# A change to a kernel

A Trainium2 kernel in Tile for eight cores. Each change is traced through the code before it is run; then its result is given, and at the end why.

## The inputs

From the reference program:

~~~python
kernel_name = 'mk_seq_postln_d2_jaxref_r4_ca66f6'
~~~

The reference program's inputs, by name, type and shape, before any split over the cores:

~~~text
L0_attn_x: bfloat16 [8, 1024, 256]
L0_attn_Wq: bfloat16 [256, 256]
L0_attn_bq: bfloat16 [256]
L0_attn_Wk: bfloat16 [256, 256]
L0_attn_bk: bfloat16 [256]
L0_attn_Wv: bfloat16 [256, 256]
L0_attn_bv: bfloat16 [256]
L0_attn_Wo: bfloat16 [256, 256]
L0_attn_bo: bfloat16 [256]
L0_ffn_controller: bfloat16 [256, 16, 4]
L0_ffn_f1: bfloat16 [256, 16, 4, 64]
L0_ffn_f2: bfloat16 [16, 4, 64, 256]
L0_ffn_bias: bfloat16 [16, 4, 64]
L1_attn_Wqkv: bfloat16 [768, 256]
L1_attn_Wproj: bfloat16 [256, 256]
L1_attn_bproj: bfloat16 [256]
L1_ffn_router_prob: bfloat16 [4, 512, 4]
L1_ffn_norm_w: bfloat16 [256]
L1_ffn_norm_b: bfloat16 [256]
L1_ffn_q_w: bfloat16 [256, 256]
L1_ffn_q_b: bfloat16 [256]
L1_ffn_k_w: bfloat16 [256, 256]
L1_ffn_k_b: bfloat16 [256]
L1_ffn_v_w: bfloat16 [256, 256]
L1_ffn_v_b: bfloat16 [256]
L1_ffn_o_w: bfloat16 [256, 256]
L1_ffn_o_b: bfloat16 [256]
~~~

## The kernel

This version passes the check below. Parts that the changes do not touch are left out, as marked.

~~~python
from contextlib import ExitStack
import numpy as np
import concourse.bass as bass
from concourse import mybir
F32 = mybir.dt.float32
F16 = mybir.dt.float16
BF16 = mybir.dt.bfloat16
I32 = mybir.dt.int32
F32R = mybir.dt.float32r
ACTF = mybir.ActivationFunctionType
ALU = mybir.AluOpType
AX = mybir.AxisListType
PSUM = bass.MemoryType.PSUM
GATHER = True
SAFE = False
MAN = {mybir.EngineType.PE}
DUP = 0
PEM = ()
WARM0 = 7
CHECK = True
FORCE = 0.0
PR1 = 1
JF2 = 0
JF1 = 0
DVM = (0,)
def input_shard_spec():
    return {"L0_attn_x": (("core_a", "core_b", "hbm"), None, None)}
def _tables():
    import ml_dtypes
    r = np.arange(32)
    f = 1.0 / 10000.0 ** ((r % 8) / 8.0)
    s = np.arange(1024)
# ... lines 33 to 35 left out
    rope = np.tile(rope, (4, 1)).astype(np.float32)
# ... lines 37 to 50 left out
    c16 = np.concatenate([ident, np.tile(early[:, None], (1, 4, 1)).reshape(128, 256)], 1).astype(np.float16)
    h2 = (p % 64 < 32).astype(np.float32)
    tie = np.tile(np.linspace(0.0, 1e-6, 16).astype(np.float32)[None], (128, 1))
# ... lines 54 to 57 left out
def kernel(tc, ins, outs):
# ... lines 59 to 64 left out
    V, S, G, T = nc.vector, nc.scalar, nc.gpsimd, nc.tensor
    SP = nc.sync
    with tc.tile_pool(name="const", bufs=1) as cp:
        x = cp.tile([128, 8, 256], BF16, name="x")
        xin = ins["L0_attn_x"][0].rearrange("(t p) d -> p t d", p=128)
        cb = cp.tile([128, 904], BF16, name="cb")
        raw = {}
        def load_w(name, ap_, eng):
            t = cp.tile([128, 2, 256], BF16, name="raw_" + name)
            eng.dma_start(t[:], ap_.rearrange("(c p) d -> p c d", p=128))
            raw[name] = t
        SP.dma_start(cb[:, 0:392], cb_d[:, 0:392])
# ... lines 77 to 81 left out
        rows = cp.tile([1, len(names), 256], BF16, name="rows")
        R = {}
        for i, n in enumerate(names):
            nc.gpsimd.dma_start(rows[0:1, i], ins[n][:].unsqueeze(0))
            R[n] = rows[0:1, i]
        cf = cp.tile([128, 534], F32, name="cf")
        SP.dma_start(cf[:, 0:22], cf_d[:, 0:22])
        rope = cp.tile([128, 1024], F32, name="rope")
        SP.dma_start(rope[:, 0:512], rope_d[:, 0:512])
        SP.dma_start(x[:, 4:8], xin[:, 4:8])
        c16t = cp.tile([128, 384], F16, name="c16t")
# ... lines 93 to 95 left out
        WT = {}
        def load_wT(name, ap_):
            r = ap_.shape[0]
            t = cp.tile([128, 2, r], BF16, name="T_" + name)
            for dc in range(2):
                SP.dma_start_transpose(out=t[:, dc], in_=ap_[:, dc * 128:(dc + 1) * 128])
            WT[name] = t
# ... lines 103 to 107 left out
        ctrl = cp.tile([128, 2, 2, 64], BF16, name="ctrl")
# ... lines 109 to 111 left out
        f1 = cp.tile([128, 2, 4096], BF16, name="f1")
        f1in = ins["L0_ffn_f1"].rearrange("(c p) n e f -> p c (n e f)", p=128)
        f2 = cp.tile([128, 32, 256], BF16, name="f2")
# ... lines 115 to 119 left out
        fb = cp.tile([32, 128], BF16, name="fb")
# ... lines 121 to 126 left out
        busy = cp.tile([128, 512], BF16, name="busy")
        V.memset(busy[:], 1.0)
        id16 = c16t[:, 0:128]
        cap = cp.tile([128, 256], BF16, name="cap")
        V.tensor_scalar(cap[:], cb[:, 392:648], -1.0, None, ALU.is_ge)
# ... lines 132 to 136 left out
        dupr = cp.tile([128, 128], F32R, name="dupr")
        V.tensor_copy(dupr[:], dup)
        ones = cp.tile([1, 512], BF16, name="ones")
        V.memset(ones[:], 1.0)
        ones32 = cp.tile([128, 32], BF16, name="ones32")
        V.memset(ones32[:], 1.0)
        shift0 = cp.tile([128, 1], F32, name="shift0")
        V.memset(shift0[:], 36.0)
        mh = cp.tile([128, 1], F32, name="mh")
# ... lines 146 to 148 left out
def _prep_and_run(env):
    class E:
        pass
    o = E()
    o.__dict__.update(env)
    o.prep = {}
    _body(o, SAFE, True)
    if CHECK:
        with o.tc.If(o.redo > 0):
            _body(o, True, False)
def _body(o, safe, first):
    tc, nc, ins, outs = o.tc, o.nc, o.ins, o.outs
    V, S, G, T, SP, cp = o.V, o.S, o.G, o.T, o.SP, o.cp
    R, WT, ident, id16, ones, bd, bd8 = o.R, o.WT, o.ident, o.id16, o.ones, o.bd, o.bd8
    x, rope, mh, prep = o.x, o.rope, o.mh, o.prep
    tag = "s" if safe else ""
    with (
        tc.tile_pool(name="act" + tag, bufs=1) as ap,
        tc.tile_pool(name="work" + tag, bufs=2) as wp,
        ExitStack() as es0,
        ExitStack() as es1,
        tc.tile_pool(name="ps_s" + tag, bufs=2, space=PSUM) as pss,
        tc.tile_pool(name="ps_m" + tag, bufs=2, space=PSUM) as psm,
    ):
        man = ExitStack()
        man.enter_context(tc.manual_schedule(engines=MAN))
        a0 = es0.enter_context(tc.tile_pool(name="act0" + tag, bufs=1))
        w0 = es0.enter_context(tc.tile_pool(name="work0" + tag, bufs=2))
        es00 = es0.enter_context(ExitStack())
        wa = es00.enter_context(tc.tile_pool(name="worka" + tag, bufs=2))
        def ps32(cols=512, tag="m"):
            return psm.tile([128, 512], F32, name=tag, tag=tag, bufs=2 if tag == "m" else 1)[:, 0:cols]
        def ps16(dt, tag="m"):
            return psm.tile([128, 1024], dt, name=tag, tag=tag, bufs=2 if tag == "m" else 1)
        def psS():
            return pss.tile([128, 2, 2, 256], F32, name="S", tag="S")
        def ps1S():
            return psS().rearrange("p a b q -> p a (b q)")[:, 0]
        def evac(out, in_, eng):
            if eng == "v":
                V.tensor_copy(out, in_)
            else:
                S.activation(out, in_, ACTF.Copy)
        def col(ps, row_ap):
            T.matmul(ps, lhsT=row_ap, rhs=ones[0:1, 0:1], start=True, stop=True)
        xT = a0.tile([128, 2, 1024], BF16, name="xT", tag="xT")
        def trans_tokens(dst, src, t0, n, idn, dt, eng, tag="m"):
            ps = ps16(dt, tag)
            pv = ps[:, 0:2 * n * 128].rearrange("p (d t e) -> p d t e", d=2, t=n)
            for i in range(n):
                for dc in range(2):
                    T.transpose(pv[:, dc, i], src[:, t0 + i, dc * 128:(dc + 1) * 128], idn)
            evac(dst[:, :, t0 * 128:(t0 + n) * 128].rearrange("p d (t e) -> p d t e", e=128), pv, eng)
        def transpose_perm(name):
            rw = o.raw[name]
            wt = cp.tile([128, 2, 16, 32], BF16, name="P_" + name)
            ps = ps16(BF16)
            pv = ps[:, 0:512].rearrange("p (d c e) -> p d c e", d=2, c=2)
            for dc in range(2):
                for c in range(2):
                    T.transpose(pv[:, dc, c], rw[:, c, dc * 128:(dc + 1) * 128], ident)
            src = ps[:, 0:512].rearrange("p (h i) -> p h i", i=16)
            dst = wt[:].rearrange("p d h i -> p (d h) i")
            V.tensor_copy(dst[:, :, 0:16], src)
            S.activation(dst[:, :, 16:24], src[:, :, 8:16], ACTF.Copy)
            S.activation(dst[:, :, 24:32], src[:, :, 0:8], ACTF.Copy)
            return wt
        def junk(ps, n):
            for _ in range(n):
                T.matmul(ps, lhsT=o.busy[:, 0:128], rhs=o.busy[:, 0:ps.shape[1]], start=True, stop=True)
        def warm(n):
            st = ps1S()
            for _ in range(n):
                T.matmul(st, lhsT=o.busy[:, 0:128], rhs=o.busy[:], start=True, stop=True)
        if first:
            warm(WARM0)
            prep["WkP"] = transpose_perm("Wk")
            bP = cp.tile([1, 2, 16, 32], BF16, name="bP")
            for i, n in enumerate(("L0_attn_bk", "L0_attn_bq")):
                bsrc = R[n].rearrange("a (h i) -> a h i", i=16)
                V.tensor_copy(bP[:, i, :, 0:16], bsrc)
                V.tensor_copy(bP[:, i, :, 16:24], bsrc[:, :, 8:16])
                V.tensor_copy(bP[:, i, :, 24:32], bsrc[:, :, 0:8])
        trans_tokens(xT, x, 0, 4, ident, BF16, "v")
        if first:
            prep["WqP"] = transpose_perm("Wq")
# ... lines 235 to 238 left out
            bqk = prep["bqk"] = cp.tile([128, 8], F32, name="bqk")
            V.tensor_copy(bqk[:], psb[:, 0:8])
        bqk, WkP, WqP = prep["bqk"], prep["WkP"], prep["WqP"]
        trans_tokens(xT, x, 4, 4, ident, BF16, "s")
        q_hat = a0.tile([128, 4, 1024], F32R, name="q_hat")
        k_hat = a0.tile([128, 4, 1024], F32R, name="k_hat")
        vaug = a0.tile([128, 8, 16, 17], F16, name="vaug")
        G.memset(vaug[:, :, :, 16:17], 1.0)
        kneg = a0.tile([128, 4], F32, name="kneg")
        xb = wa.tile([128, 8, 256], F32, name="xb", bufs=1)
        def proj_a(W, which, g, half, pool_path, ps):
# ... lines 250 to 253 left out
            ab = w0.tile([128, 512], F32R, name="ab", tag="ab", bufs=3)
            b = bqk[:, which * 4 + g:which * 4 + g + 1]
            if pool_path:
                qb = wa.tile([128, 512], F32, name="qb", bufs=2)
                S.activation(qb[:], ps, ACTF.Identity, bias=b)
                G.tensor_tensor(ab[:], qb[:], rope[:, sl], ALU.mult)
            else:
                V.scalar_tensor_tensor(ab[:], ps, b, rope[:, sl], ALU.add, ALU.mult)
            return sl, ab
        def proj_k(g, half, ps):
            sl, ab = proj_a(WkP, 0, g, half, False, ps)
            yield
            ps2 = ps32()
            T.matmul(ps2, lhsT=o.dupr[:], rhs=ab[:], start=True, stop=True)
            if half == 0 and safe:
                G.memset(kneg[:, g:g + 1], 0.0)
            elif half == 0:
                km = w0.tile([128, 1], F32, name="km", bufs=4)
                V.tensor_reduce(km[:], ps2, AX.X, ALU.max, apply_absolute_value=True)
                V.tensor_scalar(kneg[:, g:g + 1], km[:], o.nkeep, None, ALU.mult)
            S.activation(k_hat[:, g, sl], ps2, ACTF.Identity, bias=kneg[:, g:g + 1], scale=o.keep)
            yield
        def proj_q(g, half, ps):
            sl, ab = proj_a(WqP, 1, g, half, half == 0, ps)
            yield
            ps2 = ps32()
            T.matmul(ps2, lhsT=o.dupr[:], rhs=ab[:], start=True, stop=True)
            V.tensor_scalar(q_hat[:, g, sl], ps2, o.floor, None, ALU.max)
            if half == 0:
                V.tensor_tensor(q_hat[:, g, 0:64], q_hat[:, g, 0:64], o.early[:, g], ALU.mult)
            yield
        def project_v(t):
            ps = ps32(256)
            for dc in range(2):
                T.matmul(ps, lhsT=xT[:, dc, t * 128:(t + 1) * 128], rhs=WT["Wv"][:, dc, :], start=dc == 0, stop=dc == 1)
            evac(vaug[:, t, :, 0:16], ps.rearrange("p (h i) -> p h i", i=16), "s")
        def pipelined(jobs, lag):
            run = []
            for f in jobs:
                g = f()
                next(g)
                run.append(g)
                if len(run) > lag:
                    next(run.pop(0))
                yield
            for g in run:
                next(g)
            yield
        h0 = [ps1S, ps1S, lambda: ps32(tag="o"), lambda: ps32(tag="y")] * 2
        for _ in pipelined([(lambda g=g, f=f, i=i: f(g, 0, h0[2 * g + i]())) for g in range(4) for i, f in enumerate((proj_k, proj_q))], 2):
            pass
        def startup2():
            n = 0
            for _ in pipelined([(lambda g=g, f=f: f(g, 1, ps32(tag="o" if f is proj_k else "y"))) for g in range(4) for f in (proj_k, proj_q)], 2):
                if n % 2:
                    project_v(n // 2)
                yield
                n += 1
            for t in range(4, 8):
                project_v(t)
            if first:
# ... lines 315 to 317 left out
                bvc = cp.tile([128, 2], BF16, name="bvc")
                V.tensor_copy(bvc[:], psb2[:, 0:2])
                psr = ps32()
                for dc in range(2):
                    T.matmul(psr[0:1, 0:256], lhsT=bvc[:, dc:dc + 1], rhs=WT["Wo"][:, dc, :], start=dc == 0, stop=False)
                T.matmul(psr[0:1, 0:256], lhsT=ones[0:1, 0:1], rhs=R["L0_attn_bo"], start=False, stop=True)
                bo2 = prep["bo2"] = cp.tile([1, 256], F16, name="bo2")
                V.tensor_copy(bo2[:], psr[0:1, 0:256])
            psx = ps32(256)
            T.matmul(psx, lhsT=ones[0:1, 0:128], rhs=prep["bo2"][:], start=True, stop=True)
            for i in range(0, 8, 2):
                V.tensor_tensor(xb[:, i:i + 2], x[:, i:i + 2], psx.unsqueeze(1).to_broadcast([128, 2, 256]), ALU.add)
            yield
        def rsqrt_eps(out, var):
            t = wp.tile([128, 1], F32, name="lnv", bufs=4)
            G.tensor_scalar(t[:], var, 1e-5, None, ALU.add)
            G.tensor_tensor(out, t[:], mh[:], ALU.pow)
        def layernorm(pss_, outs_, eng="v", extras=None):
            n = len(pss_)
            st = wp.tile([128, n, 6], F32, name="st", tag="st%d" % n, bufs=3)
            mv = wp.tile([128, n, 2], F32, name="mv", tag="mv%d" % n, bufs=3)
            rs = wp.tile([128, n], F32, name="rs", tag="rs%d" % n, bufs=3)
            for i in range(n):
                V.bn_stats(st[:, i], pss_[i])
            for i in range(n):
                V.bn_aggr(mv[:, i], st[:, i])
            mhn = mh[:].to_broadcast([128, n])
            t = wp.tile([128, n], F32, name="lnv", tag="lnv%d" % n, bufs=3)
            V.tensor_scalar(t[:], mv[:, :, 1], 1e-5, None, ALU.add)
            G.tensor_tensor(rs[:], t[:], mhn, ALU.pow)
            if eng != "v":
                nb = wp.tile([128, n], F32, name="nb", tag="nb%d" % n, bufs=3)
                V.scalar_tensor_tensor(nb[:], mv[:, :, 0], -1.0, rs[:], ALU.mult, ALU.mult)
            for i in range(n):
                if eng == "v" or (eng == "b" and i % 2):
                    V.tensor_scalar(outs_[i], pss_[i], mv[:, i, 0:1], rs[:, i:i + 1], ALU.subtract, ALU.mult)
                else:
                    S.activation(outs_[i], pss_[i], ACTF.Identity, bias=nb[:, i:i + 1], scale=rs[:, i:i + 1])
            if extras is not None:
                v3 = wp.tile([128, 2, n], F32, name="v3", tag="v3%d" % n, bufs=3)
                V.tensor_tensor(v3[:, 0], rs[:], rs[:], ALU.mult)
                V.tensor_scalar(v3[:, 0], v3[:, 0], -1e-5, 1.0 + 1e-5, ALU.mult, ALU.add)
                G.tensor_tensor(v3[:, 1], v3[:, 0], mhn, ALU.pow)
                for i in range(n):
                    V.tensor_scalar(extras[i], outs_[i], v3[:, 1, i:i + 1], None, ALU.mult)
        x1 = a0.tile([128, 8, 256], F16, name="x1")
        Z0 = ap.tile([128, 8, 16], F32, name="Z0")
        zst = ap.tile([128, 2, 6], F32, name="zst")
        G.memset(zst[:], 1.0)
        def zstat(n, z):
            M = z.shape[0]
            V.tensor_reduce(zst[0:M, 0, n:n + 1], z, AX.XY if len(z.shape) > 2 else AX.X, ALU.max)
            V.tensor_reduce(zst[0:M, 1, n:n + 1], z, AX.XY if len(z.shape) > 2 else AX.X, ALU.min)
        recZ0 = ap.tile([128, 8, 16], F32, name="recZ0")
        Ptiles = {}
        nrow = wa.tile([128, 1024], BF16, name="nrow", bufs=1) if safe else None
        if safe:
            G.memset(nrow[:], 0.0)
        def row_max(i):
            k0 = max(i - 1, 0) * 128
            w = i * 128 + 128 - k0
            nm = wa.tile([128, 4, 4], F32, name="nm", bufs=2)
            for gp in range(2):
                for rp in range(2):
                    st = psS()
                    for ri in range(2):
                        T.matmul(st[:, ri, :, 0:w], lhsT=ident, rhs=o.mask2[:, :, 256 - w:256], start=True, stop=False)
                    for gi in range(2):
                        for ri in range(2):
                            r, g = 2 * rp + ri, 2 * gp + gi
                            T.matmul(st[:, ri, gi, 0:w], lhsT=q_hat[32 * r:32 * r + 32, g, i * 128:i * 128 + 128],
                                     rhs=k_hat[32 * r:32 * r + 32, g, k0:k0 + w], start=False, stop=gi == 1, tile_position=(32 * r, 0))
                    for ri in range(2):
                        V.tensor_reduce(nm[:, 2 * gp:2 * gp + 2, 2 * rp + ri], st[:, ri, :, 0:w], AX.X, ALU.max)
            nb = wa.tile([128, 16], BF16, name="nmb", bufs=2)
# ... lines 393 to 396 left out
        def scores(j):
            w = 256 if j < 7 else 128
            P = wa.tile([128, 2, 2, 2, 2, 256], BF16, name="P", bufs=3)
            Ptiles[j] = P
            yield from scores_(j, w, P)
# ... lines 402 to 433 left out
        def attn_out(i):
# ... lines 435 to 447 left out
            att = w0.tile([128, 16, 16], F16, name="att")
# ... lines 449 to 454 left out
            attT = wp.tile([128, 2, 128], F16, name="attT", bufs=2)
# ... lines 456 to 460 left out
            y = w0.tile([128, 256], F32, name="y0")
# ... lines 462 to 464 left out
        x2 = ap.tile([128, 8, 256], F16, name="x2")
        x2T = ap.tile([128, 2, 1024], F16, name="x2T")
        pTs, p32s = [], []
        x1Tt = []
        def router(half):
            if half == 0:
                x1Tt.append(a0.tile([128, 2, 1024], F16, name="x1T", tag="xT"))
                pTs.append(a0.tile([128, 1024], F16, name="pT"))
                p32s.append(a0.tile([128, 8, 128], F16, name="p32"))
# ... lines 474 to 481 left out
            L = w0.tile([128, 32, 16], F32, name="L", tag="ab", bufs=3)
            V.tensor_tensor(L[:], psl.rearrange("p (g t) -> p g t", t=16), o.tie.unsqueeze(1).to_broadcast([128, 32, 16]), ALU.add)
            mx = w0.tile([128, 32], F32, name="mx")
# ... lines 485 to 497 left out
        def pair(i):
            if i % 2 == 0:
                return [ps32(tag="o"), ps32(tag="y")]
            st = psS().rearrange("p a b q -> p a (b q)")
            return [st[:, 0], st[:, 1]]
# ... lines 503 to 515 left out
        def ffn(wf):
            pT = pTs[0]
            selT = wf.tile([128, 2, 64, 64], F16, name="selT", tag="big", bufs=2)
# ... lines 519 to 522 left out
            inner = wf.tile([128, 32, 64], F16, name="inner")
# ... lines 524 to 540 left out
            intT = wf.tile([128, 2, 64, 64], F16, name="intT", tag="big", bufs=2)
# ... lines 542 to 553 left out
            intN = wf.tile([128, 32, 256], F16, name="intN", tag="big", bufs=2)
            def ins_(c):
                pt = ps16(F16)
                for gq in range(4):
                    for dc in range(2):
                        gp = c * 4 + gq
                        T.transpose(pt[:, gq * 256 + dc * 128:gq * 256 + dc * 128 + 128],
                                    intT[:, dc, 2 * gp:2 * gp + 2].rearrange("p a e -> p (a e)"), id16)
                evac(intN[:, c * 4:c * 4 + 4].rearrange("p a b -> p (a b)"), pt[:], "v" if c % 2 == 0 else "s")
            def comb(t):
                py = ps32(tag="y" if t % 4 else "o").rearrange("p (t d) -> p t d", t=2)
                for k in range(2):
                    T.matmul(py[:, k], lhsT=ident, rhs=x1[:, t + k], start=k == 0, stop=False)
                for k in range(2):
                    for r in range(4):
                        T.matmul(py[32 * r:32 * r + 32, k], lhsT=pT[:, (t + k) * 128 + 32 * r:(t + k) * 128 + 32 * r + 32],
                                 rhs=intN[:, (t + k) * 4 + r], start=False, stop=k == 1, tile_position=(0, 32 * r))
                layernorm([py[:, 0], py[:, 1]], [x2[:, t], x2[:, t + 1]], "b")
            def x2t(t):
                trans_tokens(x2T, x2, t, 2, id16, F16, "v")
                l1_kv(t)
                l1_kv(t + 1)
            for f, i in ((ins_, 0), (ins_, 1), (ins_, 2), (comb, 0), (ins_, 3), (ins_, 4), (comb, 2), (ins_, 5), (x2t, 0), (ins_, 6), (comb, 4),
                         (ins_, 7), (x2t, 2), (comb, 6), (l1_q, 0), (x2t, 4), (x2t, 6), (l1_q, 1)):
                f(i)
            yield
        def segs(e):
            return [(0, 128), (1, 128)] if e == 0 else [(0, 256 >> e)]
        def prep1():
            psw = ps32()
            for i, n in enumerate(("L1_ffn_norm_w", "L1_ffn_norm_b")):
                for dc in range(2):
                    col(psw[:, i * 2 + dc:i * 2 + dc + 1], R[n][:, dc * 128:(dc + 1) * 128])
            wcol = cp.tile([128, 2], F32, name="wcol")
            V.tensor_copy(wcol[:], psw[:, 0:2])
            bm = cp.tile([128, 2, 4], BF16, name="bm")
# ... lines 590 to 593 left out
            for n in ("q_w", "k_w"):
                wd = prep[n] = cp.tile([128, 2, 8, 2, 32], F16, name="S_" + n)
# ... lines 596 to 598 left out
            wd = prep["v_w"] = cp.tile([128, 2, 256], F16, name="S_v_w")
            for dc in range(2):
                V.tensor_scalar(wd[:, dc], WT["v_w"][:, dc], wcol[:, dc:dc + 1], None, ALU.mult)
            yield
            psq = ps32()
            for i, n in enumerate(("q", "k")):
                for oc in range(2):
                    c = psq[:, i * 8 + oc * 4:i * 8 + oc * 4 + 4]
                    T.matmul(c, lhsT=R["L1_ffn_%s_b" % n][:, oc * 128:(oc + 1) * 128], rhs=ones[0:1, 0:4], start=True, stop=False)
                    for dc in range(2):
                        T.matmul(c, lhsT=WT[n + "_w"][:, dc, oc * 128:(oc + 1) * 128], rhs=bm[:, dc], start=False, stop=dc == 1)
            bcols = cp.tile([128, 2, 2, 4], F32, name="bcols")
            V.tensor_copy(bcols[:].rearrange("p a b c -> p (a b c)"), psq[:, 0:16])
            kc = cp.tile([128, 2, 4], F32, name="kc")
            V.tensor_tensor(kc[:], bcols[:, 1], bcols[:, 1, :, 0:1].to_broadcast([128, 2, 4]), ALU.subtract)
            psd = ps32()
            for i in range(2):
                T.matmul(psd[:, i * 8:i * 8 + 8], lhsT=o.dqm[:, 0, i], rhs=bcols[:, 0].rearrange("p a b -> p (a b)"), start=True, stop=True)
                T.matmul(psd[:, 16 + i * 8:24 + i * 8], lhsT=o.dqm[:, 1, i], rhs=kc[:].rearrange("p a b -> p (a b)"), start=True, stop=True)
            bqk2 = prep["bqk2"] = cp.tile([128, 2, 2, 2, 4], F32, name="bqk2")
            V.tensor_copy(bqk2[:].rearrange("p a b c d -> p (a b c d)"), psd[:, 0:32])
            yield
            vbr = prep["vbr"] = cp.tile([4, 256], F16, name="vbr")
            pv_ = ps32()
            T.matmul(pv_[0:4, 0:256], lhsT=ones[0:1, 0:4], rhs=R["L1_ffn_v_b"], start=True, stop=False)
            for dc in range(2):
                T.matmul(pv_[0:4, 0:256], lhsT=bm[:, dc], rhs=WT["v_w"][:, dc, :], start=False, stop=dc == 1)
            V.tensor_copy(vbr[:], pv_[0:4, 0:256])
            yield
        phiq = ap.tile([128, 2, 1024], F16, name="phiq")
        vv = ap.tile([128, 8, 2, 129], F16, name="vv")
        phik = ap.tile([128, 8, 256], F16, name="phik")
        G.memset(vv[:, :, :, 128:129], 1.0)
        def phi(out, ps, n):
            e = wp.tile([128, 512], F16, name="phie", bufs=3)
            S.activation(e[:, 0:n], ps, ACTF.Relu, scale=-1.0)
            S.activation(e[:, 0:n], e[:, 0:n], ACTF.Exp, scale=-1.0)
            V.scalar_tensor_tensor(out, ps, 0.0, e[:, 0:n], ALU.max, ALU.add)
        pkvs = []
        def l1_kv(t):
            ps = ps1S()
            for dc in range(2):
                T.matmul(ps, lhsT=x2T[:, dc, t * 128:(t + 1) * 128], rhs=WT["Wqkv"][:, dc, 256:768], start=dc == 0, stop=dc == 1)
            phi(phik[:, t], ps[:, 0:256], 256)
            evac(vv[:, t, :, 0:128], ps[:, 256:512].rearrange("p (c e) -> p c e", c=2), "v" if t % 2 else "s")
        def l1_sum():
            pkv = ps32(258, "o").rearrange("p (c e) -> p c e", c=2)
            for t in range(8):
                for cc in range(2):
                    T.matmul(pkv[:, cc], lhsT=phik[:, t, cc * 128:(cc + 1) * 128], rhs=vv[:, t, cc], start=t == 0 and cc == 0, stop=t == 7 and cc == 1)
            return pkv
        def l1_q(half):
            sl = slice(half * 512, half * 512 + 512)
            for cc in range(2):
                ps = ps32()
                for dc in range(2):
                    T.matmul(ps, lhsT=WT["Wqkv"][:, dc, cc * 128:(cc + 1) * 128], rhs=x2T[:, dc, sl], start=dc == 0, stop=dc == 1)
                phi(phiq[:, cc, sl], ps, 512)
        def adv(gen, n=1):
            for _ in range(n):
                next(gen, None)
        su, pr1 = startup2(), prep1()
        ro = router(0)
        if safe:
            adv(su, 99)
            for i in range(8):
                row_max(i)
        ao = [attn_out(i) for i in range(8)]
        for it in range(9):
            sc = scores(it) if it < 8 else iter(())
            for u in range(4):
                adv(sc)
                if it < 2:
                    adv(su, 2)
                if u == 0 and it >= 2:
                    adv(ao[it - 2])
                if u in (1, 2) and it >= 1:
                    adv(ao[it - 1])
                if u == 3 and it >= 2:
                    adv(ao[it - 2])
                if it >= 6 and u == 3:
                    adv(ro)
        adv(ao[7], 9)
        man.close()
        es00.close()
        with tc.tile_pool(name="workf" + tag, bufs=1, reuse_waits="tile") as wf:
            adv(router(1), 9)
            if first and PR1:
                adv(pr1, 9)
            ff = ffn(wf)
            adv(ff, 3)
            if first:
                adv(pr1, 9)
            adv(ff, 99)
        pkv = l1_sum()
        es0.close()
        a1 = es1.enter_context(tc.tile_pool(name="act1" + tag, bufs=1, reuse_waits="tile"))
        w1 = es1.enter_context(tc.tile_pool(name="work1" + tag, bufs=2, reuse_waits="tile"))
        kvb = a1.tile([128, 2, 136], F16, name="kvb")
# ... lines 698 to 700 left out
        x3 = a1.tile([128, 8, 256], F16, name="x3")
        xh = a1.tile([128, 8, 256], F16, name="xh")
        xhT = a1.tile([128, 2, 1024], F16, name="xhT")
        def l1_out():
            pd = ps32(128, "y").rearrange("p (t c e) -> p t c e", t=8, c=2)
            for t in range(8):
                for cc in range(2):
                    T.matmul(pd[:, t, cc], lhsT=phiq[:, cc, t * 128:(t + 1) * 128], rhs=kvb[:, cc, 128:136], start=True, stop=True)
            den = w1.tile([128, 8, 2, 8], F32, name="den", bufs=1)
            V.tensor_scalar(den[:], pd, 1e-6 / 1024.0, None, ALU.add)
            V.reciprocal(den[:], den[:])
            at = a1.tile([128, 8, 2, 8, 16], F16, name="at")
            attT = a1.tile([128, 8, 2, 128], F16, name="attT1")
            def s1(i):
                po = ps32().rearrange("p (t c e) -> p t c e", t=2, c=2)
                for k in range(2):
                    t = i + k
                    for cc in range(2):
                        T.matmul(po[:, k, cc], lhsT=phiq[:, cc, t * 128:(t + 1) * 128], rhs=kvb[:, cc, 0:128], start=True, stop=True)
                V.tensor_tensor(at[:, i:i + 2].rearrange("p t c h i -> p (t c h) i"), po.rearrange("p t c (h i) -> p (t c h) i", i=16),
                                den[:, i:i + 2].rearrange("p t c h -> p (t c h)").unsqueeze(2).to_broadcast([128, 32, 16]), ALU.mult)
            def s2(i):
                pt = ps16(F16, "o" if i % 4 else "y")[:, 0:512].rearrange("p (t d e) -> p t d e", t=2, d=2)
                for k in range(2):
                    af = at[:, i + k].rearrange("p c h i -> p (c h i)")
                    for dc in range(2):
                        T.transpose(pt[:, k, dc], af[:, dc * 128:(dc + 1) * 128], id16)
                evac(attT[:, i:i + 2], pt, "s")
            def s3(i):
                py = (psS()[:, 0] if i < 4 else ps32().rearrange("p (a q) -> p a q", a=2))
                for k in range(2):
                    t = i + k
                    T.matmul(py[:, k], lhsT=ident, rhs=x2[:, t], start=k == 0, stop=False)
                    T.matmul(py[:, k], lhsT=ones[0:1, 0:128], rhs=R["L1_attn_bproj"], start=False, stop=False)
                    for dc in range(2):
                        T.matmul(py[:, k], lhsT=attT[:, t, dc], rhs=WT["Wproj"][:, dc, :], start=False, stop=k == 1 and dc == 1)
                layernorm([py[:, 0], py[:, 1]], [x3[:, i], x3[:, i + 1]], "s", [xh[:, i], xh[:, i + 1]])
            def s4(i):
                trans_tokens(xhT, xh, i, 2, id16, F16, "s", "o" if i % 4 else "y")
            for f, i in ((s1, 0), (s1, 2), (s2, 0), (s1, 4), (s2, 2), (s3, 0), (s1, 6), (s2, 4), (s3, 2), (s2, 6), (s3, 4), (s3, 6),
                         (s4, 0), (s4, 2), (s4, 4), (s4, 6)):
                f(i)
        k2 = a1.tile([128, 4, 1024], F16, name="k2")
        q2 = a1.tile([128, 4, 1024], F16, name="q2")
        vf = a1.tile([128, 8, 256], F16, name="vf")
        kap = a1.tile([128, 4], F32, name="kap")
        kb = a1.tile([128, 4, 4], F32, name="kb")
        def qkv(e):
            sl = slice(e * 256, e * 256 + 256)
            sg = segs(e)
            def mm(ps, w, pr):
                for s, (dc, K) in enumerate(sg):
                    T.matmul(ps, lhsT=prep[w][0:K, dc, 2 * pr:2 * pr + 2].rearrange("p h d i -> p (h d i)"), rhs=xhT[0:K, dc, sl],
                             start=s == 0, stop=s == len(sg) - 1)
            for pr in range(4):
                oc, p = pr // 2, pr % 2
                ps = ps1S()[:, 0:256] if e == 0 and pr < 2 else ps32(256)
                mm(ps, "k_w", pr)
                if e == 0 and safe:
                    V.tensor_copy(kb[:, pr], prep["bqk2"][:, 1, p, oc])
                elif e == 0:
                    V.tensor_reduce(kap[:, pr:pr + 1], ps, AX.X, ALU.max, apply_absolute_value=True)
                    V.tensor_scalar(kap[:, pr:pr + 1], kap[:, pr:pr + 1], o.kf2, None, ALU.mult)
                    V.tensor_scalar(kb[:, pr], prep["bqk2"][:, 1, p, oc], kap[:, pr:pr + 1], None, ALU.add)
                if pr % 2:
                    V.tensor_scalar(k2[:, pr, sl], ps, o.keep2, kb[:, pr, e:e + 1], ALU.mult, ALU.add)
                else:
                    S.activation(k2[:, pr, sl], ps, ACTF.Identity, bias=kb[:, pr, e:e + 1], scale=o.keep2)
            for pr in range((4, 2, 1, 1)[e]):
                oc, p = pr // 2, pr % 2
                ps = ps32(256)
                mm(ps, "q_w", pr)
                V.tensor_scalar(q2[:, pr, sl], ps, prep["bqk2"][:, 0, p, oc, e:e + 1], o.floor2, ALU.add, ALU.max)
            for t in (2 * e, 2 * e + 1):
                ps = ps32(256)
                T.matmul(ps, lhsT=id16[0:4, e:e + 1].to_broadcast([4, 128]), rhs=prep["vbr"][:], start=True, stop=False)
                for s, (dc, K) in enumerate(sg):
                    T.matmul(ps, lhsT=xhT[0:K, dc, t * 128:(t + 1) * 128], rhs=prep["v_w"][0:K, dc, :], start=False, stop=s == len(sg) - 1)
                evac(vf[:, t], ps, "s" if t % 2 else "v")
        fin = a1.tile([128, 8, 256], BF16, name="fin")
        every = [a1.tile([128, 8, 512], BF16, name="every%d" % e) for e in range(4)] if GATHER else None
        flags = a1.tile([128, 8, 16], BF16, name="flags")
        flag = a1.tile([128, 16], BF16, name="flag")
        Z1 = a1.tile([128, 5, 256], F32, name="Z1")
        nrow1 = a1.tile([128, 1024], BF16, name="nrow1") if safe else None
        if safe:
            G.memset(nrow1[:], 0.0)
        def row_max1(t):
            e = t // 2
            nm = w1.tile([128, 8], F32, name="nm1")
            V.memset(nm[:], 0.0)
            for h in range(8 >> e):
                pr, ra = h // 2, h % 2
                st = psS().rearrange("p a b q -> p a (b q)")
                for half in range(2):
                    T.matmul(st[:, half], lhsT=q2[64 * ra:64 * ra + 64, pr, t * 128:t * 128 + 128],
                             rhs=k2[64 * ra:64 * ra + 64, pr, half * 512:half * 512 + 512], start=True, stop=True, tile_position=(64 * ra, 0))
                V.tensor_reduce(nm[:, h:h + 1], st, AX.XY, ALU.max)
            nb = w1.tile([128, 8], BF16, name="nmb1")
            V.tensor_scalar(nb[:], nm[:], -1.0, None, ALU.mult)
            ps = ps32(128)
            T.matmul(ps[0:8], lhsT=nb[:], rhs=ident, start=True, stop=True)
            V.tensor_copy(nrow1[0:8, t * 128:t * 128 + 128], ps[0:8])
        def unit(e, oc, kt0, pOZ):
            sl = slice(e * 256, e * 256 + 256)
            slots = []
            for p in range(2):
                for a in range(2):
                    if e < 2:
                        slots.append((a, p, 2 * p + a, 2 * oc + p, a, kt0))
                    elif e == 2:
                        slots.append((a, p, a, 0, a, kt0 + p))
                    else:
                        slots.append((a, p, 0, 0, 0, kt0 + 2 * p + a))
            st = psS()
            P = w1.tile([128, 2, 2, 256], BF16, name="P1", bufs=4)
            for a, p, r, pr, ra, kt in slots if safe else ():
                h = 2 * pr + ra
                T.matmul(st[:, a, p], lhsT=ident[:, h:h + 1].to_broadcast([128, 128]), rhs=nrow1[:, sl], start=p == 0, stop=False)
            for a, p, r, pr, ra, kt in slots:
                T.matmul(st[:, a, p], lhsT=k2[64 * ra:64 * ra + 64, pr, kt * 128:(kt + 1) * 128],
                         rhs=q2[64 * ra:64 * ra + 64, pr, sl], start=p == 0 and not safe, stop=p == 1, tile_position=(64 * ra, 0))
            S.activation(P[:], st[:], ACTF.Exp, scale=1.0 / 16.0)
            for z in range(2):
                for a, p, r, pr, ra, kt in slots:
                    T.matmul(pOZ[32 * r:32 * r + 32, z], lhsT=o.ones32[:] if z else vf[:, kt, oc * 128 + 32 * r:oc * 128 + 32 * r + 32],
                             rhs=P[:, a, p], start=kt == 0 and z == 0, stop=kt == 7 and z == 1, tile_position=(0, 32 * r))
        aT = a1.tile([128, 5, 256], F16, name="aT")
        def norm(e, oc, pOZ):
            M = (128, 128, 64, 32)[e]
            i = oc if e == 0 else e + 1
            V.tensor_scalar(Z1[0:M, i], pOZ[0:M, 1], 1e-30, None, ALU.max)
            rz = w1.tile([128, 256], F32, name="rz")
            V.reciprocal(rz[0:M], Z1[0:M, i])
            V.tensor_tensor(aT[0:M, i], pOZ[0:M, 0], rz[0:M], ALU.mult)
        def final(e):
            m = 256 >> e
            M = min(m, 128)
            py = ps32().rearrange("p (t d) -> p t d", t=2)
            for k in range(2):
                T.matmul(py[:, k], lhsT=ident, rhs=x3[:, 2 * e + k], start=k == 0, stop=False)
                T.matmul(py[:, k], lhsT=ident, rhs=x3[:, 2 * e + k], start=False, stop=False)
                T.matmul(py[:, k, 0:m], lhsT=ones[0:1, 0:128], rhs=R["L1_ffn_o_b"][:, 0:m], start=False, stop=False)
            for k in range(2):
                n = 2 if e == 0 else 1
                for oc in range(n):
                    T.matmul(py[:, k, 0:m], lhsT=aT[0:M, oc if e == 0 else e + 1, k * 128:k * 128 + 128], rhs=WT["o_w"][0:M, oc, 0:m],
                             start=False, stop=oc == n - 1 and k == 1)
            layernorm([py[:, 0], py[:, 1]], [fin[:, 2 * e], fin[:, 2 * e + 1]], "b" if e == 3 else "v")
            oo = outs[0].rearrange("b (e t p) d -> e p b t d", t=2, p=128)[e]
            if GATHER:
                cc = cst[0]
                cc.remote_dma_broadcast_einops(every[e][:], fin[:, 2 * e:2 * e + 2].rearrange("p t d -> p (t d)"), remote_sem=cc.sems[e],
                                               repeat="R p f -> S p R f")
                cc.wait_inc(cc.sems[e], 16, acquire=[every[e][:]])
                for b in range(8):
                    SP.dma_start(oo[:, b], every[e][:, b].rearrange("p (t d) -> p t d", t=2))
            else:
                SP.dma_start(oo[:, 0], fin[:, 2 * e:2 * e + 2])
        def newOZ(tag):
            return ps32(tag=tag).rearrange("p (z q) -> p z q", z=2)
        l1_out()
        cst = []
        esc = ExitStack()
        if GATHER:
            cst.append(esc.enter_context(tc.collective(replica_groups=[list(range(8))], shared_outs=[t[:] for t in every] + [flags[:]], sems=5)))
        qkv(0)
        if safe:
            for e in range(1, 4):
                qkv(e)
            for t in range(8):
                row_max1(t)
        pO = [newOZ("o"), newOZ("y")]
        for e in range(4):
            if e < 3 and not safe:
                qkv(e + 1)
            for oc in range(2):
                for kt in (2 * e, 2 * e + 1):
                    unit(0, oc, kt, pO[oc])
        for oc in range(2):
            norm(0, oc, pO[oc])
        for e in range(1, 4):
            pO = newOZ("o" if e % 2 else "y")
            for kt in range(0, 8, (1, 1, 2, 4)[e]):
                unit(e, 0, kt, pO)
                if kt == 2 and e == 1:
                    final(0)
                if kt == 4 and e == 2:
                    final(1)
            norm(e, 0, pO)
        final(2)
        final(3)
        if not safe and CHECK:
            for e in range(4):
                for i in ((0, 1) if e == 0 else (e + 1,)):
                    zstat(1 + i, Z1[0:(128, 128, 64, 32)[e], i])
            zstat(0, Z0[:])
            zz = a1.tile([128, 4], F32, name="zz")
            V.reduce_max(zz[:, 0:1], zst[:, 0], axis=AX.X)
            V.tensor_reduce(zz[:, 1:2], zst[:, 1], AX.X, ALU.min)
            V.tensor_scalar(zz[:, 2:3], zz[:, 0:1], 1e35, None, ALU.is_le)
            V.tensor_scalar(zz[:, 3:4], zz[:, 1:2], 1e-29, zz[:, 2:3], ALU.is_ge, ALU.mult)
            V.tensor_scalar(flag[:], zz[:, 3:4].to_broadcast([128, 16]), -1.0, 1.0 + FORCE, ALU.mult, ALU.add)
            if GATHER:
                cc = cst[0]
# ... lines 906 to 910 left out
            psf = ps32(1)
            T.matmul(psf[0:1], lhsT=flag[:, 0:1], rhs=o.busy[:, 0:1], start=True, stop=True)
            redo = cp.tile([1, 1], I32, name="redo")
            V.tensor_copy(redo[:], psf[0:1])
        esc.close()
    if not safe and CHECK:
        o.redo = nc.values_load(redo[0:1, 0:1], min_val=0, max_val=256)
~~~

## The check

Each version is built for the chip and then run in the instruction-level simulator with its race detector on. The run must end, and the outputs must be finite and agree with the reference within bounds. A version can fail by a data race, a semaphore race, a deadlock, NaN or inf, wrong values, a read of memory that it has not written, or a refusal by the build. The simulator fills memory that was never written with NaN and refuses most reads of bytes that still belong to an earlier tile. Tile gives a tile its slot at its first write; tiles of one tag take their slots in the order in which the code first writes them, while other ready work may be reordered; a deadlock over slots is found when the kernel is built. The race detector takes semaphore waits and drains, with what follows from them, as order. Queue order serves between TensorE's matmuls and transposes, except in the row-tile case below; on another engine it does not order a compute instruction's write after an earlier compute instruction's read, whatever the distance. It also counts as data races, when nothing orders them, two engines on one PSUM bank and 32-partition quadrant, reads included; two matmuls from different row tiles of one tiling mode into one bank and quadrant; and two Pool instructions in which different Q7 cores both read or both write the same 16 partitions, the cores being counted from each operand's start partition. A wait on an engine's compute instruction covers its earlier compute instructions. Most reads of SBUF or PSUM bytes last written under another tensor's name are refused, padding included.

## Change 1, to the kernel above

~~~diff
--- before.py
+++ after.py
@@ -20,6 +20,10 @@
 CHECK = True
 FORCE = 0.0
 PR1 = 1
+MAN2 = {mybir.EngineType.PE}
+FIN = (20, 27, 30)
+J4 = (0, 0, 0, 0)
+PB = 8
 JF2 = 0
 JF1 = 0
 DVM = (0,)
@@ -192,8 +196,12 @@
         def col(ps, row_ap):
             T.matmul(ps, lhsT=row_ap, rhs=ones[0:1, 0:1], start=True, stop=True)
         xT = a0.tile([128, 2, 1024], BF16, name="xT", tag="xT")
-        def trans_tokens(dst, src, t0, n, idn, dt, eng, tag="m"):
+        def junk(ps, n):
+            for _ in range(n):
+                T.matmul(ps, lhsT=o.busy[:, 0:128], rhs=o.busy[:, 0:ps.shape[1]], start=True, stop=True)
+        def trans_tokens(dst, src, t0, n, idn, dt, eng, tag="m", jk=0):
             ps = ps16(dt, tag)
+            junk(ps[:].bitcast(F32), jk)
             pv = ps[:, 0:2 * n * 128].rearrange("p (d t e) -> p d t e", d=2, t=n)
             for i in range(n):
                 for dc in range(2):
@@ -213,9 +221,6 @@
             S.activation(dst[:, :, 16:24], src[:, :, 8:16], ACTF.Copy)
             S.activation(dst[:, :, 24:32], src[:, :, 0:8], ACTF.Copy)
             return wt
-        def junk(ps, n):
-            for _ in range(n):
-                T.matmul(ps, lhsT=o.busy[:, 0:128], rhs=o.busy[:, 0:ps.shape[1]], start=True, stop=True)
         def warm(n):
             st = ps1S()
             for _ in range(n):
@@ -736,7 +741,7 @@
                         T.matmul(py[:, k], lhsT=attT[:, t, dc], rhs=WT["Wproj"][:, dc, :], start=False, stop=k == 1 and dc == 1)
                 layernorm([py[:, 0], py[:, 1]], [x3[:, i], x3[:, i + 1]], "s", [xh[:, i], xh[:, i + 1]])
             def s4(i):
-                trans_tokens(xhT, xh, i, 2, id16, F16, "s", "o" if i % 4 else "y")
+                trans_tokens(xhT, xh, i, 2, id16, F16, "s", "o" if i % 4 else "y", J4[i // 2])
             for f, i in ((s1, 0), (s1, 2), (s2, 0), (s1, 4), (s2, 2), (s3, 0), (s1, 6), (s2, 4), (s3, 2), (s2, 6), (s3, 4), (s3, 6),
                          (s4, 0), (s4, 2), (s4, 4), (s4, 6)):
                 f(i)
@@ -766,18 +771,20 @@
                     V.tensor_scalar(k2[:, pr, sl], ps, o.keep2, kb[:, pr, e:e + 1], ALU.mult, ALU.add)
                 else:
                     S.activation(k2[:, pr, sl], ps, ACTF.Identity, bias=kb[:, pr, e:e + 1], scale=o.keep2)
+                yield
             for pr in range((4, 2, 1, 1)[e]):
                 oc, p = pr // 2, pr % 2
                 ps = ps32(256)
                 mm(ps, "q_w", pr)
                 V.tensor_scalar(q2[:, pr, sl], ps, prep["bqk2"][:, 0, p, oc, e:e + 1], o.floor2, ALU.add, ALU.max)
+                yield
             for t in (2 * e, 2 * e + 1):
                 ps = ps32(256)
                 T.matmul(ps, lhsT=id16[0:4, e:e + 1].to_broadcast([4, 128]), rhs=prep["vbr"][:], start=True, stop=False)
                 for s, (dc, K) in enumerate(sg):
                     T.matmul(ps, lhsT=xhT[0:K, dc, t * 128:(t + 1) * 128], rhs=prep["v_w"][0:K, dc, :], start=False, stop=s == len(sg) - 1)
                 evac(vf[:, t], ps, "s" if t % 2 else "v")
-        fin = a1.tile([128, 8, 256], BF16, name="fin")
+                yield
         every = [a1.tile([128, 8, 512], BF16, name="every%d" % e) for e in range(4)] if GATHER else None
         flags = a1.tile([128, 8, 16], BF16, name="flags")
         flag = a1.tile([128, 16], BF16, name="flag")
@@ -801,6 +808,7 @@
             ps = ps32(128)
             T.matmul(ps[0:8], lhsT=nb[:], rhs=ident, start=True, stop=True)
             V.tensor_copy(nrow1[0:8, t * 128:t * 128 + 128], ps[0:8])
+        sums = {}
         def unit(e, oc, kt0, pOZ):
             sl = slice(e * 256, e * 256 + 256)
             slots = []
@@ -813,7 +821,7 @@
                     else:
                         slots.append((a, p, 0, 0, 0, kt0 + 2 * p + a))
             st = psS()
-            P = w1.tile([128, 2, 2, 256], BF16, name="P1", bufs=4)
+            P = w1.tile([128, 2, 2, 256], BF16, name="P1", bufs=PB)
             for a, p, r, pr, ra, kt in slots if safe else ():
                 h = 2 * pr + ra
                 T.matmul(st[:, a, p], lhsT=ident[:, h:h + 1].to_broadcast([128, 128]), rhs=nrow1[:, sl], start=p == 0, stop=False)
@@ -821,10 +829,23 @@
                 T.matmul(st[:, a, p], lhsT=k2[64 * ra:64 * ra + 64, pr, kt * 128:(kt + 1) * 128],
                          rhs=q2[64 * ra:64 * ra + 64, pr, sl], start=p == 0 and not safe, stop=p == 1, tile_position=(64 * ra, 0))
             S.activation(P[:], st[:], ACTF.Exp, scale=1.0 / 16.0)
-            for z in range(2):
-                for a, p, r, pr, ra, kt in slots:
-                    T.matmul(pOZ[32 * r:32 * r + 32, z], lhsT=o.ones32[:] if z else vf[:, kt, oc * 128 + 32 * r:oc * 128 + 32 * r + 32],
-                             rhs=P[:, a, p], start=kt == 0 and z == 0, stop=kt == 7 and z == 1, tile_position=(0, 32 * r))
+            yield
+            for a, p, r, pr, ra, kt in slots:
+                T.matmul(pOZ[32 * r:32 * r + 32, 0], lhsT=vf[:, kt, oc * 128 + 32 * r:oc * 128 + 32 * r + 32],
+                         rhs=P[:, a, p], start=kt == 0, stop=False, tile_position=(0, 32 * r))
+            z = sums.setdefault((e, oc), [])
+            n = (8, 8, 4, 2)[e]
+            u = z[-1][1] + 1 if z else 0
+            z.append((P, u, 1))
+            while e < 3 and len(z) > 1 and z[-1][2] == z[-2][2] and z[-1][2] < (4 if u < 4 else 2):
+                (A, _, k), (B, _, _) = z[-2:]
+                V.tensor_tensor(A[:], A[:], B[:], ALU.add)
+                z[-2:] = [(A, u, 2 * k)]
+            if u == n - 1:
+                for i, (A, _, _) in enumerate(z):
+                    for a, p, r, pr, ra, kt in slots:
+                        T.matmul(pOZ[32 * r:32 * r + 32, 1], lhsT=o.ones32[:], rhs=A[:, a, p], start=False, stop=i == len(z) - 1 and (e < 2 or p == 1 and (e == 2 or a == 1)),
+                                 tile_position=(0, 32 * r))
         aT = a1.tile([128, 5, 256], F16, name="aT")
         def norm(e, oc, pOZ):
             M = (128, 128, 64, 32)[e]
@@ -860,35 +881,47 @@
         def newOZ(tag):
             return ps32(tag=tag).rearrange("p (z q) -> p z q", z=2)
         l1_out()
+        fin = a1.tile([128, 8, 256], BF16, name="fin", tag="at")
         cst = []
         esc = ExitStack()
         if GATHER:
             cst.append(esc.enter_context(tc.collective(replica_groups=[list(range(8))], shared_outs=[t[:] for t in every] + [flags[:]], sems=5)))
-        qkv(0)
+        for _ in qkv(0):
+            pass
         if safe:
             for e in range(1, 4):
-                qkv(e)
+                for _ in qkv(e):
+                    pass
             for t in range(8):
                 row_max1(t)
-        pO = [newOZ("o"), newOZ("y")]
-        for e in range(4):
-            if e < 3 and not safe:
-                qkv(e + 1)
-            for oc in range(2):
-                for kt in (2 * e, 2 * e + 1):
-                    unit(0, oc, kt, pO[oc])
-        for oc in range(2):
-            norm(0, oc, pO[oc])
-        for e in range(1, 4):
-            pO = newOZ("o" if e % 2 else "y")
-            for kt in range(0, 8, (1, 1, 2, 4)[e]):
-                unit(e, 0, kt, pO)
-                if kt == 2 and e == 1:
-                    final(0)
-                if kt == 4 and e == 2:
-                    final(1)
-            norm(e, 0, pO)
-        final(2)
+        man2 = esc.enter_context(tc.manual_schedule(engines=MAN2))
+        pO = {(0, 0): newOZ("o"), (0, 1): newOZ("y")}
+        units = [(0, oc, kt) for e in range(4) for oc in range(2) for kt in (2 * e, 2 * e + 1)]
+        units += [(e, 0, kt) for e in range(1, 4) for kt in range(0, 8, (1, 1, 2, 4)[e])]
+        last = {(e, oc): max(i for i, u in enumerate(units) if u[:2] == (e, oc)) for e, oc in [(0, 0), (0, 1), (1, 0), (2, 0), (3, 0)]}
+        prev = None
+        qg = iter(())
+        for i, u in enumerate(units + [None]):
+            if i < 16 and i % 4 == 0:
+                adv(qg, 99)
+                qg = qkv(i // 4 + 1) if i < 12 and not safe else iter(())
+            g = None
+            if u is not None:
+                e, oc, kt = u
+                if (e, oc) not in pO:
+                    pO[e, oc] = newOZ("moy"[e - 1])
+                g = unit(e, oc, kt, pO[e, oc])
+                next(g)
+            adv(qg, 2)
+            if prev is not None:
+                adv(prev, 2)
+                for k, j in last.items():
+                    if j == i - 1:
+                        norm(*k, pO[k])
+            prev = g
+            for e, j in enumerate(FIN):
+                if i == j:
+                    final(e)
         final(3)
         if not safe and CHECK:
             for e in range(4):
~~~

### Trace

1. The diff, hunk by hunk.
   - Constants: `MAN2`, `FIN`, `J4`, `PB` are added.
   - `junk` moves above `trans_tokens`. The latter gains `jk` and the call `junk(ps[:].bitcast(F32), jk)` on its PSUM tile (tag m, o or y).
   - `s4` passes `J4[i // 2]`.
   - `qkv` becomes a generator. `fin` is moved out of its old place.
   - `sums = {}` is added. Tag P1 goes from 4 to `PB` = 8 slots.
   - `unit` becomes a generator. The z=1 matmuls now read bf16 tiles that VectorE has added together in place.
   - `fin` is allocated after `l1_out()` with `tag="at"`.
   - The tail is re-sequenced with PE in manual order. `pO` uses tags o, y, m, o, y. `norm` and `final` are placed by index.

2. The `junk` hunk. `J4` is all zeros and the default `jk` is 0, so `for _ in range(n)` emits nothing. Only `ps[:].bitcast(F32)` is evaluated, over 1024 two-byte elements, which is 512 fp32 and one 2 KiB bank. `junk` is defined before it is called. Positional order in `s4` is eng "s", then tag, then jk, which matches the signature. No instruction changes.

3. `qkv` as generator: does every caller drain it, and does data arrive in time? `for _ in qkv(0): pass` drains it, and the safe branch drains 1 to 3. In the main loop, i=0 starts qkv(1), i=4 qkv(2), i=8 qkv(3), each after `adv(qg, 99)`.
   - Yields are 4+2+2 = 8 for e=1 and 4+1+2 = 7 for e=2 and e=3. At two per trip over four trips all pieces are out, and the `adv(qg, 99)` at i=4, 8, 12 comes before that trip's unit.
   - Unit 4 is (0,0,2). It reads `k2` columns 256:384 and, at i=5, `vf[:, 2]`, both from qkv(1). Unit 8 has kt=4 from qkv(2), and unit 12 has kt=6 from qkv(3). At i=12 `qg` becomes empty.
   - `q2` for e=1 to 3 is complete before unit 16. Every read follows its writer in code.

4. Unit list: 16 units for e=0 in pairs (oc0 kt0, kt1, oc1 kt0, kt1, oc0 kt2, ...), 16 to 23 for e=1, 24 to 27 for e=2, 28 and 29 for e=3. `last` is 13, 15, 23, 27, 29.
   - `adv(prev, 2)` runs the half after the `yield`, then hits the end, which `next(gen, None)` absorbs.
   - `norm` is emitted at i = 14, 16, 24, 28 and 30, right after the half that issued the sums.
   - `final(0)` at 20 needs norms of 14 and 16. `final(1)` at 27 needs 24. `final(2)` at 30 needs 28. `final(3)` follows norm 3 of i=30.
   - `for e, j in enumerate(FIN)` overwrites `e`, but the next trip rebinds it, and the generator holds its own parameter. It closes.

5. The merging. For n=8: u=0 gives [1]; u=1 [2]; u=2 [2,1]; u=3 [2,1,1] to [2,2] to [4]; u=4 [4,1]; u=5 [4,2]; u=6 [4,2,1]; u=7 [4,2,1,1] to [4,2,2], where 2 < 2 stops it.
   - Each P enters exactly one sum. The stored second field is `u`, so the next `z[-1][1] + 1` is right.
   - For e=2, n=4 ends as [4]. For e=3 there is no merging, so two tiles.
   - Is adding by slot legitimate? For e<2 slot (a,p) always means row group 2p+a. For e=2 it means r=a with alternate keys. Sums over keys are all that Z needs, and all four slots are multiplied by `ones32` into their own `r`. Correct.

6. Can the in-place add spoil the O product? The z=0 matmuls that read `P[:, a, p]` are written before `V.tensor_tensor(A[:], A[:], B[:], ALU.add)`, and Tile tracks that write-after-read with a wait. The later z=1 matmul reads A after the adds.
   - Operands all start at partition 0, in SBUF, bf16 and dense. The output has exactly the first input's pattern, and `tensor_tensor` has no 2-port mode, so the half-split hazard does not arise. The instruction is legal.

7. Accuracy. At most two bf16 roundings per element enter a Z that sums 128 partitions and several tiles. Their random parts average down, and numerators stay unrounded. bf16 has fp32's exponent range, so large exponentials do not overflow sooner in any material way. The total shift is well below one bf16 step of the output. No wrong value is seen.

8. Written-bits in `pOZ`. The tile is [128,2,256] fp32, one bank. `start=kt == 0` on z=0 clears the bank's bits per written quadrant.
   - e<2: each slot has its own quadrant r=0..3 and starts once. e=2: kt=0 at p=0 starts r=0 and r=1 once each; p=1 has kt=1. e=3: only kt=0 starts quadrant 0.
   - The first z=1 matmul comes much later with start False, finds clear bits and overwrites; later ones add. This is the Trainium skill's idiom of a single first_mm per bank and quadrant with disjoint columns.
   - Stops: e<2 on each quadrant of the last tile; e=2 at p=1 for each a; e=3 at p=1, a=1. Every written quadrant closes before `norm`.

9. P1 slots. An accumulator now lives until its sum is added into an earlier tile or its group ends. Before trip 14's second half the live tiles are 0, 8, 12, 13 (oc0), 2, 10 (oc1) and 14 itself: seven.
   - At i=12: 0, 8, 2, 10, 11, 12, six. At i=6: 0, 4, 5, 2, 6, five. At i=24: 16, 20, 22, 23, 24, five.
   - Would strict rotation matter? Tile 8 would then need tile 0's slot, which frees only after unit 13. The allocator takes slots from a free pool, so a freed slot (that of 1 or 3) serves. Seven is within eight, and no cycle forms.

10. PSUM tags under fixed PE order. pss has 2 tiles of 2 banks. m has 2, o 1 and y 1, so 8 banks.
   - pO(1,0) takes one m slot from i=17 to norm at 24. `final(0)` at 20 uses the other m, last held by qkv(3), already evacuated.
   - pO(2,0) on o follows norm at 14. pO(3,0) on y follows norm at 16. `final(1..3)` alternate on m after norm 24 frees one.
   - Every allocation is preceded in code by the release it needs, so PE's fixed order has a serial execution.

11. Bank conflicts and row tiles. Scores put `a` in its own bank of `psS`, with `ra` equal to a for e<3 and 0 for e=3, so one unit never has two row tiles in one bank. Between units on the same slot lies the Exp read and its wait. O and Z matmuls all use row 0. Nothing unordered is found.

12. `fin` on tag at: `at` is 8·2·8·16·2 = 4096 bytes, `fin` 8·256·2 = 4096 bytes. The last readers of `at` are the `s2` transposes in `l1_out`. `fin` is first written in `final(0)`, and Tile waits for the release. Reads of `fin[:, 2 * e:2 * e + 2]` follow layernorm writes covering all 512 columns under the name `fin`. `shared_outs` never listed `fin`. No stale read.

13. Space: P1 grows 4·2048 = 8192 bytes and `fin` gives back 4096, net +4 KiB per partition. Parts of the const pool are left out (kernel), so the total is not formed here. The visible phase-two pools come to roughly 102 KiB, about what the freed phase-one pools held. This stays a residual risk.

14. Semaphores and exit: `final` runs in order 0 to 3 with unchanged `cc.sems[e]`. `man2` is entered inside `esc` and leaves before the collective. No PE instruction before the flag matmul reads data that arrives from a remote core. Lines 906 to 910 are left out and unchanged.

15. Weighing: no certain fault appears. The riskiest new access is the in-place add on P, ordered after the z=0 matmuls by Tile's tracking, with the seven-of-eight slot count next and SBUF space third. The forecast is that the version should pass.

Verdict before the run: it passes the check (chance of passing: 75 in 100).

### Result

The version passed the check.

## Why change 1 passed

A near version deadlocked:

~~~text
concourse.bass_interp.DeadlockException: Deadlock detected!
Tile P1_2369 (needed by I-2374, InstActivation from kernel.py::832) is waiting for a slot of tag 'P1' (without tag= or offset=, a tile's tag is its name) of pool 'work1' (bufs=3); all of that tag's slots are held by P1_2284, P1_2314, P1_2351.
If the tiles on a line above must be live at the same time, raise bufs= for their tag or give some of them another tag.
Core 0, ins I-2391, InstActivation from kernel.py::832 deadlocked waiting for instruction I-2374, InstActivation from kernel.py::832 to start in instruction I-2391
[cut]
~~~

From that version to this one:

~~~diff
--- before.py
+++ after.py
@@ -24,5 +24,5 @@
 FIN = (20, 27, 30)
 J4 = (0, 0, 0, 0)
-PB = 3
+PB = 8
 JF2 = 0
 JF1 = 0
@@ -786,5 +786,4 @@
                 evac(vf[:, t], ps, "s" if t % 2 else "v")
                 yield
-        fin = a1.tile([128, 8, 256], BF16, name="fin")
         every = [a1.tile([128, 8, 512], BF16, name="every%d" % e) for e in range(4)] if GATHER else None
         flags = a1.tile([128, 8, 16], BF16, name="flags")
@@ -883,4 +882,5 @@
             return ps32(tag=tag).rearrange("p (z q) -> p z q", z=2)
         l1_out()
+        fin = a1.tile([128, 8, 256], BF16, name="fin", tag="at")
         cst = []
         esc = ExitStack()
~~~

The change could most easily have broken over slots of `P1`. A tile that holds a running sum now stays live until that sum is added into an earlier tile or, if it is one of those left, until the sums at `u == n - 1`, instead of being released after its own unit. `PB = 8` keeps this safe.

In the near version `PB = 3`. Its message names holders P1_2284, P1_2314 and P1_2351 and a waiter P1_2369. The spacing of these numbers and the merge loop make them, likely, units 0, 2, 4 and 5. Unit 0 holds oc 0's pair sum, unit 2 holds oc 1's, and unit 4 is a lone tile with count 1 beside a count of 2. Unit 4 can merge only with unit 5, and unit 5's Exp has no slot. I-2391, likely unit 6's Exp, queues behind I-2374.

Counted in code order, the worst place is unit 14's Exp: tiles 0, 8, 12, 13, 2, 10 and 14, seven in all. Eight slots hold them. The rule, that a tile keeps its slot until its last reader, comes from the message and the code. The deadlock yields no program.

The other differing lines reuse the 4096 bytes of `at` for `fin`. They likely make room and do not bear on the deadlock.

On a chip. No chip run of this version is shown, and a pass in the simulator leaves that open.

The trace in hindsight. The forecast was right. Step 9 decided it: its counts seven, six, five and five recount correctly. Its "allocator takes slots from a free pool" was an assumption. The near message supports it: under rotation unit 3 would already have waited for unit 0's slot, whereas units 0, 2 and 4 likely hold the three.

Step 13 is about 3 KiB high in "roughly 102 KiB": the printed non-safe tiles of `act1` and `work1` add to about 101,300 bytes, 99 KiB. Its comparison with phase one rested on left-out lines; the pass settles that the space fits. The pass also settles the accuracy doubt of step 7 and the slot handover of step 12 for this run.

To carry over. When a change keeps a rotating tile alive as a running sum, replay the merge loop unit by unit across interleaved groups and compare the peak of live tiles with `bufs`.
